# A change to a kernel

A Trainium2 kernel in raw Bass. Each change is traced through the code before it is run; then its result is given, and at the end why.

## The inputs

From the reference program:

~~~python
kernel_name = 'mk_vit_tower_d2_tok_img768_r4_dc9360'
~~~

The reference program's inputs, by name, type and shape:

~~~text
x: float32 [64, 3, 96, 96]
L0_tok_ln1_g: float32 [768]
L0_tok_ln1_b: float32 [768]
L0_tok_W: float32 [768, 192]
L0_tok_b: float32 [192]
L0_tok_ln2_g: float32 [192]
L0_tok_ln2_b: float32 [192]
L0_tok_cls_token: float32 [192]
L0_tok_pos_embed: float32 [1, 37, 192]
L0_attn_Wq: float32 [192, 256]
L0_attn_Wk: float32 [192, 256]
L0_attn_Wv: float32 [192, 256]
L0_attn_Wo: float32 [256, 192]
L0_attn_Wg: float32 [192, 192]
L0_ffn_phi: float32 [192, 64, 1]
L0_ffn_scale: float32 [1]
L0_ffn_w1: float32 [64, 192, 768]
L0_ffn_b1: float32 [64, 768]
L0_ffn_w2: float32 [64, 768, 192]
L0_ffn_b2: float32 [64, 192]
L1_attn_fc1_w: float32 [96, 192]
L1_attn_fc1_b: float32 [96]
L1_attn_convA_w: float32 [64, 96]
L1_attn_convA_b: float32 [64]
L1_attn_convB_w: float32 [96, 64]
L1_attn_convB_b: float32 [96]
L1_attn_qkv_w: float32 [288, 96]
L1_attn_qkv_b: float32 [288]
L1_attn_rpb: float32 [4, 9, 9]
L1_attn_proj_w: float32 [96, 96]
L1_attn_proj_b: float32 [96]
L1_attn_fc2_w: float32 [192, 96]
L1_attn_fc2_b: float32 [192]
L1_ffn_gate_w: float32 [8, 192]
L1_ffn_w13: float32 [8, 1024, 192]
L1_ffn_w2: float32 [8, 192, 512]
L1_ffn_norm_w: float32 [8, 192]
~~~

## The kernel

This version passes the check below. Parts that the changes do not touch are left out, as marked.

~~~python
from contextlib import ExitStack
import concourse.bass as bass
from concourse import mybir
from concourse.alu_op_type import AluOpType as ALU
import numpy as np
ACT = mybir.ActivationFunctionType
AX = mybir.AxisListType
F32 = mybir.dt.float32
I32 = mybir.dt.int32
B, C_IN, IMG, PATCH = 64, 3, 96, 16
NP_ = (IMG // PATCH) ** 2
S = NP_ + 1
# ... lines 13 to 16 left out
TP = GB * S
T = 22
# ... lines 19 to 27 left out
WN, CONV, NHN = 96, 64, 4
DN = WN // NHN
# ... lines 30 to 34 left out
VT = T + 4
VW = 32
PAIR = 2 * TP
EX, EH = 8, 512
# ... lines 39 to 49 left out
PACK_C = [("fc1", HALF, 2 * WN), ("conva", WN, CONV), ("convb", CONV, WN), ("wq", WN, WN), ("wk", WN, WN),
          ("wv", WN, WN), ("proj", NHN * VW, WN), ("fc2", WN, ED), ("bv", TP, WN), ("bfc2", TP, ED),
          ("bfc1", WN, 1), ("bconva", CONV, 1), ("bconvb", WN, 1), ("bq", WN, 1), ("bk", WN, 1), ("bproj", WN, 1),
          ("head", WN, NHN), ("router", HALF, 2 * EX), ("before", TP, TP), ("count", TP, SP_), ("number", TP, T), ("spare", SP_, NST), ("real", TP, T),
# ... lines 54 to 60 left out
def after(t, k):
    return not isinstance(t, int) or t >= k
def over_tiles(eng, stages, n, unroll=2, tail=0):
    lags = max(lag for lag, _ in stages)
    head = -(-(lags + 2) // unroll) * unroll
    stop = head + (n - tail - head) // unroll * unroll
    def turn(s):
        for lag, step in stages:
            if 0 <= s - lag < n:
                step(s - lag, (s - lag) % unroll)
    for s in range(head):
        turn(s)
    with eng.Fori(head, stop - unroll + 1, unroll) as i:
        for u in range(unroll):
            for lag, step in stages:
                step(i + (u - lag), (u - lag) % unroll)
    for s in range(stop, n + lags):
        turn(s)
def tower(nc, ins, rows_out, dbg=None, stop=99):
    with ExitStack() as ctx:
# ... lines 81 to 89 left out
        bank = [ctx.enter_context(nc.psum_tensor(f"bank{i}", [128, 512], F32)) for i in range(8)]
# ... lines 91 to 113 left out
        Cc = {name: of(cc, colC, name) for name in colC}
# ... lines 115 to 195 left out
        near = [sb(f"near{v}", [TP, NHN, KW]) for v in range(2)]
        bias = [sb(f"bias{v}", [TP, NHN, KW]) for v in range(4)]
        xg = sb("xg", [WN, XCOLS])
        kT = sb("kT", [WN, XCOLS])
        hp = [sb(f"hp{b}", [TP, 2, ED]) for b in range(2)]
        hpT = [sb(f"hpT{b}", [HALF, 2, PAIR]) for b in range(2)]
        fx = [sb(f"fx{b}", [WN, PAIR]) for b in range(2)]
        fa = [sb(f"fa{b}", [CONV, PAIR]) for b in range(2)]
        fs = [sb(f"fs{b}", [WN, PAIR]) for b in range(2)]
        vsrc = [sb(f"vsrc{b}", [WN, TP]) for b in range(2)]
        vn = [sb(f"vn{q}", [TP, NHN, VW]) for q in range(4)]
        vl = [sb(f"vl{i}", [TP, NHN, VW]) for i in range(3)]
        qx = [sb(f"qx{b}", [WN, NHN, TP]) for b in range(2)]
        nl = [sb(f"nl{q}", [TP, NHN, KW]) for q in range(4)]
        nm = [sb(f"nm{b}", [TP, NHN]) for b in range(2)]
        nn = [sb(f"nn{b}", [TP, NHN]) for b in range(2)]
        nsum = [sb(f"nsum{b}", [TP, NHN]) for b in range(2)]
        nr = [sb(f"nr{b}", [TP, NHN]) for b in range(2)]
        pTa = [sb(f"pTa{b}", [TP, NHN, 2, TP]) for b in range(2)]
        pTb = [sb(f"pTb{b}", [S, NHN, TP]) for b in range(2)]
        noT = [sb(f"noT{b}", [NHN * VW, TP]) for b in range(2)]
        nz = [sb(f"nz{b}", [WN, TP]) for b in range(2)]
# ... lines 218 to 276 left out
        s_fv = sem("value_source_copied")
        s_fV = sem("value_product")
        s_fVc = sem("values_stored")
        s_nQ = sem("query_product")
        s_nq = sem("queries_spread")
        s_nS = sem("near_scores")
# ... lines 283 to 288 left out
        s_nA = sem("near_av")
        s_nr = sem("near_reciprocal")
        s_nw = sem("near_weights_normalized")
        s_noc = sem("near_oT_copied")
# ... lines 293 to 396 left out
        def embed_sp(sp):
# ... lines 398 to 405 left out
            over_tiles(sp, [(0, load_x)], T, unroll=4)
            sp.dma_start(cb[:], ins["cb"]).then_inc(s_cbi, 16)
            sp.dma_start(cc[:], ins["cc"]).then_inc(s_cci, 16)
        def embed_pool(pool):
# ... lines 410 to 417 left out
            over_tiles(pool, [(0, gain)], T)
# ... lines 419 to 421 left out
        def h_norm_constants(dve, layer):
# ... lines 423 to 434 left out
            nc.vector.reciprocal(hrs[:], hsd[:]).then_inc(s_ln, 1)
        def attention_act(act):
# ... lines 437 to 449 left out
            def values(t, b):
# ... lines 451 to 455 left out
            over_tiles(act, [(0, copy_hT), (1, features), (1, values)], T)
        def embed_act(act):
# ... lines 458 to 468 left out
            over_tiles(act, [(0, std_x), (2, std_y)], T)
        def embed_dve(dve):
# ... lines 471 to 491 left out
            def shift(t, q):
                b = q % 2
                dve.wait_ge(s_xsd, t + 1)
                nc.vector.reciprocal(xrs[b][:], xsd[b][:]).then_inc(s_xrs, 1)
# ... lines 496 to 511 left out
            def norm_y(t, q):
                b = q % 2
                dve.wait_ge(s_ysd, t + 1)
                nc.vector.reciprocal(yrs[b][:], ysd[b][:]).then_inc(s_yrs, 1)
# ... lines 516 to 522 left out
            over_tiles(dve, [(0, stats_x), (1, shift), (2, bias_y), (3, norm_y), (4, stats_h)], T, unroll=4)
        def attention_dve(dve):
# ... lines 525 to 545 left out
            def normalize_out(t, b):
# ... lines 547 to 549 left out
                nc.vector.reciprocal(rden[b][:], den[b][:]).then_inc(s_bd, 1)
# ... lines 551 to 554 left out
            def residual(t, b):
# ... lines 556 to 561 left out
            over_tiles(dve, [(0, normalize), (3, mask), (2, feature), (4, residual), (3, normalize_out)], T)
        def embed_pe(pe):
# ... lines 564 to 580 left out
            over_tiles(pe, [(0, product)], T, unroll=4)
        def attention_pe(pe):
# ... lines 583 to 611 left out
            def values(t, b):
# ... lines 613 to 630 left out
            over_tiles(pe, [(0, transpose_h), (2, scores), (1, products), (3, project), (2, values)], T)
        def dispatch_act(act):
# ... lines 633 to 643 left out
            def exps(t, q):
# ... lines 645 to 658 left out
            over_tiles(act, [(0, copy_T), (1, exps), (3, store)], T, unroll=4)
        def dispatch_dve(dve):
# ... lines 661 to 663 left out
            nc.vector.reciprocal(phinv[:], phinv[:]).then_inc(s_ph, 1)
# ... lines 665 to 677 left out
            nc.vector.reciprocal(hnorm[:], hnorm[:]).then_inc(s_ph, 1)
# ... lines 679 to 698 left out
            def weights(t, q):
                b = q % 2
                dve.wait_ge(s_cce, t + 1)
                nc.vector.reciprocal(crec[b][:], csum[b][:]).then_inc(s_ccr, 1)
# ... lines 703 to 707 left out
                nc.vector.reciprocal(drec[b][:], dsum[b][:]).then_inc(s_cds, 1)
# ... lines 709 to 712 left out
            def spread(t, q):
# ... lines 714 to 718 left out
            over_tiles(dve, [(0, normalize), (3, spread), (1, maxima), (1, weights)], T, unroll=4)
        def dispatch_pe(pe):
# ... lines 721 to 734 left out
            def logits(t, q):
# ... lines 736 to 759 left out
            over_tiles(pe, [(1, logits), (0, transpose_x), (3, inputs), (2, transpose_d)], T, unroll=4)
        def experts_sp(sp):
            def load(p, q):
                if isinstance(p, int) and p == RING // 2:
# ... lines 764 to 774 left out
            over_tiles(sp, [(0, load), (RING, store)], NPAIR, unroll=RING)
        def experts_pool(pool):
# ... lines 777 to 782 left out
            over_tiles(pool, [(0, stage)], NPAIR, unroll=RING)
        def experts_act(act):
# ... lines 785 to 800 left out
            over_tiles(act, [(0, copy_h), (1, gelu), (2, output)], NPAIR, unroll=RING)
        def hidden_bank(b, part):
            return bank[2 * b + part][:, 0:HB // 2 * 128].rearrange("p (j k) -> p j k", j=HB // 2)
        def experts_dve(dve):
# ... lines 805 to 821 left out
            over_tiles(dve, [(0, copy_h), (1, bias)], NPAIR, unroll=RING)
        def experts_pe(pe):
# ... lines 824 to 841 left out
                if after(p, 1):
                    pe.wait_ge(s_db, p)
                for j in range(HB):
                    k = j % (HB // 2) * 128
                    last = nc.tensor.transpose(bank[4 + j // (HB // 2)][:, k:k + 128], eh[b][:, j, :], ident)
                last.then_inc(s_dt, 1)
            def output(p, q):
                b = q % 2
                pe.wait_ge(s_w2[q], 16 // RING * (p - q) + 16)
                pe.wait_ge(s_dg, p + 1)
                if after(p, 2):
                    pe.wait_ge(s_do, p - 1)
                for j in range(HB):
                    for e in range(2):
                        last = nc.tensor.matmul(bank[6 + b][e * B:(e + 1) * B, 0:ED], eg[b][:, j, e, :], w2s[q][:, e, j, :], start=(j == 0), stop=(j == HB - 1))
                last.then_inc(s_dy, 1)
            over_tiles(pe, [(0, hidden), (1, transposes), (2, output)], NPAIR, unroll=RING)
        def combine_sp(sp):
            for b in range(2):
                sp.wait_ge(s_eo[b], 16 * NPAIR // 2)
            def load(t, q):
                if after(t, 4):
                    sp.wait_ge(s_ey, t - 3)
                m = t * GB
                sp.dma_start(e1[q][0:NE], ys_of[:, bass.ds(m, 1), :]).then_inc(s_w1[q], 16)
                if not (isinstance(t, int) and t == T - 1):
                    sp.dma_start(e1[q][NE:2 * NE], ys_of[:, bass.ds(m + 1, 1), :]).then_inc(s_w1[q], 16)
                    sp.dma_start(e2[q][:], ys_of[:, bass.ds(m + 2, 1), :]).then_inc(s_w1[q], 16)
            over_tiles(sp, [(0, load)], T, unroll=4, tail=1)
        def combine_pool(pool):
            def bias(t, q):
                pool.wait_ge(s_w1[q], 12 * (t - q) + n_w1 + (48 if not (isinstance(t, int) and t == T - 1) else 16))
                nc.gpsimd.tensor_tensor(e1[q][:], e1[q][:], Bc["b2r"], ALU.add)
                nc.gpsimd.tensor_tensor(e2[q][:], e2[q][:], Bc["b2r"][0:NE], ALU.add).then_inc(s_eb, 1)
            over_tiles(pool, [(0, bias)], T, unroll=4, tail=1)
        def combine_act(act):
            def copy(t, b):
                act.wait_ge(s_eT, t + 1)
                if after(t, 2):
                    act.wait_ge(s_ey, t - 1)
                nc.scalar.copy(c1[b][:], bank[6][:, 0:TP]).then_inc(s_eTa, 1)
            over_tiles(act, [(0, copy)], T)
        def combine_dve(dve):
            def spread(t, b):
                if after(t, 2):
                    dve.wait_ge(s_eT, t - 1)
                nc.vector.tensor_tensor(cw[b][:], ce[:, t, :].unsqueeze(1).to_broadcast([TP, GB, NE]), image.unsqueeze(2).to_broadcast([TP, GB, NE]), ALU.mult).then_inc(s_ecw, 1)
            def copy(t, b):
                dve.wait_ge(s_eT, t + 1)
                if after(t, 2):
                    dve.wait_ge(s_ey, t - 1)
                nc.vector.tensor_copy(c2[b][:], bank[7][0:NE, 0:TP]).then_inc(s_eTd, 1)
            def residual(t, b):
                dve.wait_ge(s_ey, t + 1)
                nc.vector.tensor_tensor(h[:, t, :], h[:, t, :], bank[b][0:TP, 0:ED], ALU.add).then_inc(s_h, 1)
                dve.wait_ge(s_h, 2 * T + t + 1)
                nc.vector.bn_stats(hst[:, t, :], h[:, t, :]).then_inc(s_hst, 1)
            over_tiles(dve, [(0, spread), (1, copy), (2, residual)], T)
        def combine_pe(pe):
            pe.wait_ge(s_do, NPAIR)
            def transposes(t, q):
                b = q % 2
                pe.wait_ge(s_ecw, t + 1)
                if after(t, 1):
                    pe.wait_ge(s_eTa, t)
                    pe.wait_ge(s_eTd, t)
                spread = cw[b][:].rearrange("p g n -> p (g n)")
                nc.tensor.transpose(bank[6][:, 0:TP], spread[:, 0:128], ident[0:TP, 0:TP])
                nc.tensor.transpose(bank[7][0:NE, 0:TP], spread[:, 128:3 * NE], ident[0:TP, 0:TP]).then_inc(s_eT, 1)
            def product(t, q):
                b = q % 2
                pe.wait_ge(s_eTa, t + 1)
                pe.wait_ge(s_eTd, t + 1)
                pe.wait_ge(s_eb, t + 1)
                if after(t, 2):
                    pe.wait_ge(s_h, 2 * T + t - 1)
                nc.tensor.matmul(bank[b][0:TP, 0:ED], c1[b][:], e1[q][:], start=True, stop=False)
                nc.tensor.matmul(bank[b][0:TP, 0:ED], c2[b][:], e2[q][:], start=False, stop=True).then_inc(s_ey, 1)
            over_tiles(pe, [(0, transposes), (1, product)], T, unroll=4)
        def value_columns(j):
# ... lines 922 to 928 stand in the diff
            sp.dma_start(masks[:], ins["masks"]).then_inc(s_nin, 16)
            for v in range(2):
                sp.dma_start(near[v][:], ins["near"][v]).then_inc(s_nin, 16)
            for b in range(2):
                sp.dma_start(w13[b][:], ins["w13"][b]).then_inc(s_w13[b], 16)
                sp.dma_start(w2r[b][:], ins["w2r"][b]).then_inc(s_w2r[b], 16)
        def near_pool(pool):
            pool.wait_ge(s_ey, T)
            nc.gpsimd.memset(xg[:, 0:PADR * S], 0.0)
            nc.gpsimd.memset(xg[:, XCOLS - PADR * S:XCOLS], 0.0)
            nc.gpsimd.memset(kT[:, 0:PADR * S], 0.0)
            nc.gpsimd.memset(kT[:, XCOLS - PADR * S:XCOLS], 0.0)
            for v in vn + vl:
                last = nc.gpsimd.memset(v[:], 0.0)
            last.then_inc(s_pad, 1)
            def add_normalized(p, b):
                pool.wait_ge(s_hn, 2 * T + 2 * p + 2)
                nc.gpsimd.tensor_tensor(h[:, bass.ds(2 * p, 2), :], h[:, bass.ds(2 * p, 2), :], hp[b][:], ALU.add).then_inc(s_ha, 1)
            over_tiles(pool, [(0, add_normalized)], T // 2)
            pool.wait_ge(s_ha, T // 2)
            pool.wait_ge(s_fg, T // 2)
            def source(j):
                if after(j, 2):
                    pool.wait_ge(s_fV, j - 1)
                nc.gpsimd.tensor_copy(vsrc[j % 2 if isinstance(j, int) else source.b][:], xg[:, bass.ds(value_columns(j), TP)]).then_inc(s_fv, 1)
            def sources(t, q):
                source.b = q % 2
                for j in value_tiles(t):
                    source(j)
            def normalize_w(t, q):
                b = q % 2
                pool.wait_ge(s_nr, t + 1)
                nc.gpsimd.tensor_tensor(nl[q][:], nl[q][:], nr[b][:].unsqueeze(2).to_broadcast([TP, NHN, KW]), ALU.mult).then_inc(s_nw, 1)
            def residual(t, q):
                b = q % 2
# ... lines 964 to 969 stand in the diff
            def copy_T(p, b):
                act.wait_ge(s_hTr, 2 * T + p + 1)
                if after(p, 2):
                    act.wait_ge(s_f1, p - 1)
                nc.scalar.copy(hpT[b][:], bank[0][0:HALF, 0:2 * PAIR].rearrange("p (c q) -> p c q", c=2)).then_inc(s_hTc, 1)
            def conva(p, b):
                act.wait_ge(s_fA, p + 1)
                if after(p, 2):
                    act.wait_ge(s_fB, p - 1)
                nc.scalar.activation(fa[b][:], bank[2][0:CONV, 0:PAIR], ACT.Identity, bias=Cc["bconva"]).then_inc(s_fAc, 1)
            def gelu(p, b):
                act.wait_ge(s_fs, p + 1)
                nc.scalar.activation(xg[:, bass.ds(PADR * S + p * PAIR, PAIR)], fs[b][:], ACT.Gelu).then_inc(s_fg, 1)
            over_tiles(act, [(0, copy_T), (2, conva), (3, gelu)], T // 2)
        def near_dve(dve):
            h_norm_constants(dve, 2)
            dve.wait_ge(s_ln, 15)
            dve.wait_ge(s_cci, 16)
            dve.wait_ge(s_pad, 1)
            def normalize(p, b):
                if after(p, 2):
                    dve.wait_ge(s_hTr, 2 * T + p - 1)
                    dve.wait_ge(s_ha, p - 1)
                for i in range(2):
                    last = nc.vector.tensor_scalar(hp[b][:, i, :], h[:, 2 * p + i, :], hmean[:, bass.ds(2 * p + i, 1)], hrs[:, bass.ds(2 * p + i, 1)], ALU.subtract, ALU.mult)
                last.then_inc(s_hn, 2)
            def fc1(p, b):
                dve.wait_ge(s_f1, p + 1)
                if after(p, 2):
                    dve.wait_ge(s_fs, p - 1)
                    dve.wait_ge(s_fA, p - 1)
                nc.vector.tensor_scalar(fx[b][:], bank[1][0:WN, 0:PAIR], Cc["bfc1"], None, ALU.add).then_inc(s_f1c, 1)
            def convb(p, b):
                dve.wait_ge(s_fB, p + 1)
                if after(p, 2):
                    dve.wait_ge(s_fg, p - 1)
                nc.vector.scalar_tensor_tensor(out=fs[b][:], in0=bank[3][0:WN, 0:PAIR], scalar=Cc["bconvb"], in1=fx[b][:], op0=ALU.add, op1=ALU.add).then_inc(s_fs, 1)
            def keys(p, b):
                dve.wait_ge(s_fK, p + 1)
                nc.vector.tensor_scalar(kT[:, bass.ds(PADR * S + p * PAIR, PAIR)], bank[4][0:WN, 0:PAIR], Cc["bk"], None, ALU.add).then_inc(s_fKc, 1)
            over_tiles(dve, [(0, normalize), (3, convb), (1, fc1), (4, keys)], T // 2)
            dve.wait_ge(s_nin, 48)
            for v in range(4):
                last = nc.vector.tensor_tensor(bias[v][:], near[v == 3][:], masks[:, v, :].unsqueeze(1).to_broadcast([TP, NHN, KW]), ALU.add)
            last.then_inc(s_nb, 1)
            dve.wait_ge(s_nb, 1)
# ... lines 1016 to 1031 stand in the diff
                if after(t, 2):
                    dve.wait_ge(s_ne, t - 1)
                if after(t, 4):
                    dve.wait_ge(s_nT, t - 3)
                for head in range(NHN):
                    dve.wait_ge(s_nS, 4 * t + head + 1)
                    nc.vector.memset(tick[:, head:head + 1], 0.0)
                    nc.vector.tensor_tensor_reduce(nl[q][:, head, :], bank[1 + head % 2][0:TP, 0:KW], bias[v][:, head, :], 1.0, -3.0e38, ALU.add, ALU.max, nm[b][:, head:head + 1]).then_inc(s_nl, 1)
                dve.wait_ge(s_nl, 4 * t + 4)
                nc.vector.tensor_scalar(nn[b][:], nm[b][:], -1.0, None, ALU.mult).then_inc(s_nm, 1)
            def reciprocal(t, q):
                b = q % 2
                dve.wait_ge(s_ne, t + 1)
                if after(t, 2):
                    dve.wait_ge(s_nw, t - 1)
                nc.vector.reciprocal(nr[b][:], nsum[b][:]).then_inc(s_nr, 1)
            def copy_w(t, q):
                b = q % 2
                dve.wait_ge(s_nT, t + 1)
                if after(t, 2):
                    dve.wait_ge(s_nA, t - 1)
                nc.vector.tensor_copy(pTa[b][:, 2:4], bank[4][0:TP, 0:4 * TP].rearrange("p (h c q) -> p h c q", h=2, c=2)).then_inc(s_nTd, 1)
            def residual(t, q):
                b = q % 2
                dve.wait_ge(s_nF, t + 1)
                dve.wait_ge(s_nh2, t + 1)
# ... lines 1058 to 1064 stand in the diff
                act.wait_ge(s_nm, t + 1)
                if after(t, 2):
                    act.wait_ge(s_nr, t - 1)
                for head in range(NHN):
                    last = nc.scalar.activation(nl[q][:, head, :], nl[q][:, head, :], ACT.Exp, bias=nn[b][:, head:head + 1], accum_out=nsum[b][:, head:head + 1])
                last.then_inc(s_ne, 1)
            def copy_w(t, q):
                b = q % 2
                act.wait_ge(s_nT, t + 1)
                if after(t, 2):
                    act.wait_ge(s_nA, t - 1)
                nc.scalar.copy(pTa[b][:, 0:2], bank[3][0:TP, 0:4 * TP].rearrange("p (h c q) -> p h c q", h=2, c=2))
                nc.scalar.copy(pTb[b][:], bank[5][0:S, 0:4 * TP].rearrange("p (h q) -> p h q", h=NHN)).then_inc(s_nTa, 1)
            def copy_o(t, q):
                b = q % 2
                act.wait_ge(s_nA, t + 1)
                if after(t, 2):
                    act.wait_ge(s_nP, t - 1)
                nc.scalar.copy(noT[b][:], bank[6][:, 0:TP]).then_inc(s_noc, 1)
            def proj(t, q):
                b = q % 2
                act.wait_ge(s_nP, t + 1)
# ... lines 1087 to 1093 stand in the diff
            def transpose_h(p, b):
                pe.wait_ge(s_hn, 2 * T + 2 * p + 2)
                if after(p, 1):
                    pe.wait_ge(s_hTc, 2 * T + p)
                for c in range(2):
                    for i in range(2):
                        last = nc.tensor.transpose(bank[0][0:HALF, c * PAIR + i * TP:c * PAIR + (i + 1) * TP], hp[b][:, i, c * HALF:(c + 1) * HALF], ident[0:TP, 0:TP])
                last.then_inc(s_hTr, 1)
            def fc1(p, b):
                pe.wait_ge(s_hTc, 2 * T + p + 1)
                if after(p, 1):
                    pe.wait_ge(s_f1c, p)
                for c in range(2):
                    last = nc.tensor.matmul(bank[1][0:WN, 0:PAIR], Cc["fc1"][:, c * WN:(c + 1) * WN], hpT[b][:, c, :], start=(c == 0), stop=(c == 1))
                last.then_inc(s_f1, 1)
            def conva(p, b):
                pe.wait_ge(s_f1c, p + 1)
                if after(p, 1):
                    pe.wait_ge(s_fAc, p)
                nc.tensor.matmul(bank[2][0:CONV, 0:PAIR], Cc["conva"], fx[b][:], start=True, stop=True).then_inc(s_fA, 1)
            def convb(p, b):
                pe.wait_ge(s_fAc, p + 1)
                if after(p, 1):
                    pe.wait_ge(s_fs, p)
                nc.tensor.matmul(bank[3][0:WN, 0:PAIR], Cc["convb"], fa[b][:], start=True, stop=True).then_inc(s_fB, 1)
            def keys(p, b):
                pe.wait_ge(s_fg, p + 1)
                if after(p, 1):
                    pe.wait_ge(s_fKc, p)
                nc.tensor.matmul(bank[4][0:WN, 0:PAIR], Cc["wk"], xg[:, bass.ds(PADR * S + p * PAIR, PAIR)], start=True, stop=True).then_inc(s_fK, 1)
            over_tiles(pe, [(3, convb), (0, transpose_h), (1, fc1), (2, conva), (4, keys)], T // 2)
            pe.wait_ge(s_fKc, T // 2)
            pe.wait_ge(s_hTc, 2 * T + T // 2)
# ... lines 1127 to 1142 stand in the diff
                for head in heads:
                    if after(t, 1) or head >= 2:
                        pe.wait_ge(s_nl, 4 * t + head - 1)
                    nc.tensor.matmul(bank[1 + head % 2][0:TP, 0:KW], qx[q % 2][:, head, :], kT[:, bass.ds(first, KW)], start=True, stop=True).then_inc(s_nS, 1)
            def transpose_w(t, q):
                pe.wait_ge(s_nw, t + 1)
                if after(t, 1):
                    pe.wait_ge(s_nTa, t)
                    pe.wait_ge(s_nTd, t)
                for head in range(NHN):
                    for c in range(2):
                        k = (head % 2 * 2 + c) * TP
                        nc.tensor.transpose(bank[3 + head // 2][0:TP, k:k + TP], nl[q][:, head, c * TP:(c + 1) * TP], ident[0:TP, 0:TP])
                    last = nc.tensor.transpose(bank[5][0:S, head * TP:(head + 1) * TP], nl[q][:, head, 2 * TP:KW], ident[0:TP, 0:TP])
                last.then_inc(s_nT, 1)
            def values_out(t, q):
                b = q % 2
# ... lines 1160 to 1167 stand in the diff
                    for head in range(NHN):
                        p = pTa[b][:, head, i, :] if i < 2 else pTb[b][:, head, :]
                        v = tiles[i][:, head, :] if i < 2 else tiles[i][0:S, head, :]
                        last = nc.tensor.matmul(bank[6][head * VW:(head + 1) * VW, 0:TP], v, p, start=(i == 0), stop=(i == 2))
                last.then_inc(s_nA, 1)
            def proj(t, q):
                pe.wait_ge(s_noc, t + 1)
                if after(t, 1):
                    pe.wait_ge(s_h, 3 * T + t)
                nc.tensor.matmul(bank[7][0:WN, 0:TP], Cc["proj"], noT[q % 2][:], start=True, stop=True).then_inc(s_nP, 1)
            def fc2(t, q):
                pe.wait_ge(s_nz, t + 1)
                nc.tensor.matmul(bank[7][0:TP, 0:ED], nz[q % 2][:], Cc["fc2"], start=True, stop=True).then_inc(s_nF, 1)
            over_tiles(pe, [(0, query), (3, values), (1, lambda t, q: scores(t, q, (0, 1))), (5, proj),
                            (1, lambda t, q: scores(t, q, (2, 3))), (3, transpose_w), (5, fc2), (4, values_out)], T, unroll=4, tail=2)
        def route_act(act):
            h_std(act, 3)
            act.wait_ge(s_ph, 9 + 2)
            nc.scalar.activation(zrt[:], zsq[:], ACT.Sqrt, bias=eps6[:], scale=4.0).then_inc(s_hsd, 1)
            def copy_T(t, b):
                act.wait_ge(s_hTr, 5 * T // 2 + t + 1)
                if after(t, 2):
                    act.wait_ge(s_gl, t - 1)
                nc.scalar.copy(hnT[b][:], bank[0][0:HALF, 0:2 * TP].rearrange("p (c q) -> p c q", c=2)).then_inc(s_hTc, 1)
            over_tiles(act, [(0, copy_T)], T)
            act.wait_ge(s_rt, 1)
            nc.scalar.activation(wexp[:], wdif[:], ACT.Exp).then_inc(s_re, 1)
        def route_pe(pe):
            def transpose_h(t, b):
                pe.wait_ge(s_hn, 3 * T + t + 1)
                if after(t, 1):
                    pe.wait_ge(s_hTc, 5 * T // 2 + t)
                for c in range(2):
                    last = nc.tensor.transpose(bank[0][0:HALF, c * TP:(c + 1) * TP], hn[b][:, c * HALF:(c + 1) * HALF], ident[0:TP, 0:TP])
                last.then_inc(s_hTr, 1)
            def router(t, b):
                pe.wait_ge(s_hTc, 5 * T // 2 + t + 1)
                for c in range(2):
                    last = nc.tensor.matmul(bank[1][0:TP, bass.ds(t * EX, EX)], hnT[b][:, c, :], Cc["router"][:, c * EX:(c + 1) * EX], start=(c == 0), stop=(c == 1))
                last.then_inc(s_gl, 1)
            over_tiles(pe, [(0, transpose_h), (1, router)], T)
            pe.wait_ge(s_rt, 2)
            marks = hots[:].rearrange("p t e -> p (t e)")
            nc.tensor.matmul(bank[2][0:TP, 0:T * EX], Cc["before"], marks, start=True, stop=True)
            nc.tensor.matmul(bank[3][0:TP, 0:T * EX], ones[0:TP, 0:TP], marks, start=True, stop=True).then_inc(s_rp, 1)
            def slots(t, b):
                pe.wait_ge(s_oh, t + 1)
                for k in range(2):
                    last = nc.tensor.matmul(bank[4][0:SP_, 0:2 * NST], ohp[b][:, k, :], ohc[b][:, k, :], start=isinstance(t, int) and t == 0 and k == 0, stop=isinstance(t, int) and t == T - 1 and k == 1)
                last.then_inc(s_ohp, 1)
            over_tiles(pe, [(0, slots)], T, tail=1)
        def route_dve(dve):
            h_norm_constants(dve, 3)
            dve.wait_ge(s_ln, 20)
            nc.vector.memset(eps6[:], 1e-6)
            nc.vector.tensor_tensor(zsq[:], hvar[:], hrs[:], ALU.mult).then_inc(s_ph, 1)
            dve.wait_ge(s_ph, 9 + 1)
            nc.vector.tensor_tensor(zsq[:], zsq[:], hrs[:], ALU.mult).then_inc(s_ph, 1)
            dve.wait_ge(s_hsd, 5)
            nc.vector.reciprocal(zs[:], zrt[:]).then_inc(s_ph, 1)
            dve.wait_ge(s_ph, 9 + 3)
            nc.vector.scalar_tensor_tensor(out=zs[:], in0=zs[:], scalar=2.0, in1=hrs[:], op0=ALU.mult, op1=ALU.mult).then_inc(s_ph, 1)
            dve.wait_ge(s_ph, 9 + 4)
            def normalize(t, b):
                if after(t, 2):
                    dve.wait_ge(s_hTr, 5 * T // 2 + t - 1)
                nc.vector.tensor_scalar(hn[b][:], h[:, t, :], hmean[:, bass.ds(t, 1)], hrs[:, bass.ds(t, 1)], ALU.subtract, ALU.mult).then_inc(s_hn, 1)
                nc.vector.tensor_scalar(zk[:, t, :], h[:, t, :], hmean[:, bass.ds(t, 1)], zs[:, bass.ds(t, 1)], ALU.subtract, ALU.mult).then_inc(s_gz, 1)
            over_tiles(dve, [(0, normalize)], T)
            per_row = lambda a: a.unsqueeze(2).to_broadcast([TP, T, EX])
            index = Cc["count"][:, 0:EX].unsqueeze(1).to_broadcast([TP, T, EX])
            real = Cc["real"].unsqueeze(1).to_broadcast([TP, 2, T])
            dve.wait_ge(s_gl, T)
            logits = bank[1][0:TP, 0:T * EX].rearrange("p (t e) -> p t e", e=EX)
            r = 0
            for k in range(2):
                lg = lg2[:] if k else logits
                nc.vector.tensor_reduce(top[:, k, :], lg, AX.X, ALU.max).then_inc(s_r, 1)
                dve.wait_ge(s_r, r + 1)
                if k == 1:
# ... lines 1248 to 1257 left out
                if k == 0:
                    nc.vector.scalar_tensor_tensor(out=lg2[:], in0=hot[:, 0], scalar=-1e30, in1=logits, op0=ALU.mult, op1=ALU.add).then_inc(s_r, 1)
# ... lines 1260 to 1263 left out
            nc.vector.tensor_tensor(hots[:], hots[:], per_row(Cc["real"]), ALU.mult).then_inc(s_rt, 1)
# ... lines 1265 to 1301 left out
            nc.vector.reciprocal(wts[:, 0, :], wsum[:]).then_inc(s_r, 1)
# ... lines 1303 to 1307 left out
            def marks(t, b):
                if after(t, 2):
                    dve.wait_ge(s_ohp, t - 1)
                for k in range(2):
                    nc.vector.tensor_scalar(ohp[b][:, k, :], Cc["count"], prow[:, k, bass.ds(t, 1)], None, ALU.is_equal)
                    tile_of = (Cc["count"][:, 0:NST], col[:, k, bass.ds(t, 1)])
                    nc.vector.tensor_scalar(ohc[b][:, k, 0:NST], *tile_of, Cc["number"][:, bass.ds(t, 1)], ALU.is_equal, ALU.mult)
                    last = nc.vector.tensor_scalar(ohc[b][:, k, NST:2 * NST], *tile_of, wts[:, k, bass.ds(t, 1)], ALU.is_equal, ALU.mult)
                last.then_inc(s_oh, 1)
            over_tiles(dve, [(0, marks)], T)
            dve.wait_ge(s_ohp, T)
            number = bank[4][0:SP_, 0:NST]
            nc.vector.scalar_tensor_tensor(out=empty[:], in0=number, scalar=0.5, in1=Cc["spare"], op0=ALU.is_lt, op1=ALU.mult)
# ... lines 1321 to 1336 left out
            over_tiles(dve, [(0, own_rows)], T)
# ... lines 1338 to 1377 left out
        def routed_pe(pe):
# ... lines 1379 to 1410 left out
            over_tiles(pe, [(1, gate_up), (0, transposes), (1, outputs)], EX)
        def routed_act(act):
            def store_z(e, b):
                for g in range(2):
# ... lines 1415 to 1418 left out
                    nc.scalar.activation(zT[b][:, 0, g * HS:(g + 1) * HS], bank[0][0:HALF, 0:HS], ACT.Copy, scale=Cc["gain"][:, bass.ds(e, 1)]).then_inc(s_zc[0], 1)
# ... lines 1420 to 1432 left out
            over_tiles(act, [(1, silu), (0, store_z), (1, copy_y)], EX)
        def routed_dve(dve):
            def store_z(e, b):
                for g in range(2):
# ... lines 1437 to 1439 left out
                    nc.vector.tensor_scalar(zT[b][:, 1, g * HS:(g + 1) * HS], bank[1][0:HALF, 0:HS], Cc["gain"][:, bass.ds(e + EX, 1)], None, ALU.mult).then_inc(s_zc[1], 1)
# ... lines 1441 to 1454 left out
            over_tiles(dve, [(1, hidden), (0, store_z), (1, copy_y)], EX)
# ... lines 1456 to 1534 left out
def lay_out(i):
# ... lines 1536 to 1568 left out
    masks, near = np.zeros((TP, 4, KW), np.float32), np.zeros((2, TP, NHN, KW), np.float32)
    rpb = f["L1_attn_rpb"]
    for v, (q0, k0) in enumerate([(0, -PADR), (GB, GB - PADR), ((T - 2) * GB, (T - 2) * GB - PADR), ((T - 1) * GB, B - WIN)]):
# ... lines 1572 to 1576 left out
        if v in (1, 3):
            dr, dt = kr - qr[:, None] + WIN - 1, ktok[None] - tok[:, None] + WIN - 1
            ok = (dr >= 0) & (dr < 2 * WIN - 1) & (dt >= 0) & (dt < 2 * WIN - 1)
            for n in range(NHN):
                near[v // 2, :, n] = np.where(ok, rpb[n][np.where(ok, dr, 0), np.where(ok, dt, 0)], 0)
    qkv, bqkv = f["L1_attn_qkv_w"], f["L1_attn_qkv_b"]
    cc = pack_rows(PACK_C, {
        "fc1": chunks(f["L1_attn_fc1_w"].T), "conva": f["L1_attn_convA_w"].T, "convb": f["L1_attn_convB_w"].T,
        "wq": qkv[0:WN].T, "wk": qkv[WN:2 * WN].T, "wv": qkv[2 * WN:].T,
        "proj": np.pad(f["L1_attn_proj_w"].T.reshape(NHN, DN, WN), ((0, 0), (0, VW - DN), (0, 0))).reshape(NHN * VW, WN),
        "fc2": f["L1_attn_fc2_w"].T, "bv": rows(bqkv[2 * WN:], TP), "bfc2": rows(f["L1_attn_fc2_b"], TP),
        "bfc1": col(f["L1_attn_fc1_b"]), "bconva": col(f["L1_attn_convA_b"]), "bconvb": col(f["L1_attn_convB_b"]),
        "bq": col(bqkv[0:WN]), "bk": col(bqkv[WN:2 * WN]), "bproj": col(f["L1_attn_proj_b"]),
        "head": (np.arange(WN)[:, None] // DN == np.arange(NHN)[None, :]).astype(np.float32) * np.float32(DN ** -0.5),
# ... lines 1591 to 1619 left out
~~~

## The check

Each version is built for the chip and then run in the instruction-level simulator with its race detector on. The run must end, and the outputs must be finite and agree with the reference within bounds. A version can fail by a data race, a semaphore race, a deadlock, NaN or inf, wrong values, a read of memory that it has not written, or a refusal by the build. The simulator fills memory that was never written with NaN and refuses most reads of bytes that still belong to an earlier tile. The race detector takes semaphore waits and drains, with what follows from them, as order. Queue order serves between TensorE's matmuls and transposes, except in the row-tile case below; on another engine it does not order a compute instruction's write after an earlier compute instruction's read, whatever the distance. It also counts as data races, when nothing orders them, two engines on one PSUM bank and 32-partition quadrant, reads included; two matmuls from different row tiles of one tiling mode into one bank and quadrant; and two Pool instructions in which different Q7 cores both read or both write the same 16 partitions, the cores being counted from each operand's start partition. A wait on an engine's compute instruction covers its earlier compute instructions. Most reads of SBUF or PSUM bytes last written under another tensor's name are refused, padding included.

## Change 1, to the kernel above

~~~diff
--- before.py
+++ after.py
@@ -922,7 +922,7 @@
             return j * TP if not isinstance(j, int) or j <= T else (B - WIN + PADR) * S + (j - T - 1) * TP
         def value_tiles(t):
             if isinstance(t, int):
-                return {0: [0, 1, 2], T - 1: [T + 1, T + 2, T + 3]}.get(t, [t + 2])
+                return [T + 1, T + 2, T + 3] if t == T - 1 else [t + 2]
             return [t + 2]
         def near_sp(sp):
             sp.wait_ge(s_ey, T)
@@ -964,6 +964,8 @@
                 if after(t, 2):
                     pool.wait_ge(s_h, 3 * T + t - 1)
                 nc.gpsimd.tensor_tensor(h2[b][:], h[:, t, :], Cc["bfc2"], ALU.add).then_inc(s_nh2, 1)
+            for j in range(2):
+                source(j)
             over_tiles(pool, [(2, sources), (2, normalize_w), (5, residual)], T, unroll=4, tail=2)
         def near_act(act):
             h_std(act, 2)
@@ -1016,16 +1018,21 @@
             def spread(t, q):
                 b = q % 2
                 dve.wait_ge(s_nQ, t + 1)
+                if after(t, 3):
+                    dve.wait_ge(s_fV, t)
                 if after(t, 2):
                     dve.wait_ge(s_nS, 4 * t - 4)
                 nc.vector.scalar_tensor_tensor(out=qx[b][:], in0=bank[0][0:WN, 0:TP].unsqueeze(1).to_broadcast([WN, NHN, TP]), scalar=Cc["bq"], in1=Cc["head"].unsqueeze(2).to_broadcast([WN, NHN, TP]), op0=ALU.add, op1=ALU.mult).then_inc(s_nq, 1)
+            def value(j, dst):
+                dve.wait_ge(s_fV, j + 1)
+                nc.vector.tensor_tensor(dst[:, :, 0:DN], bank[0][0:TP, 128:128 + WN].rearrange("p (h d) -> p h d", h=NHN), Cc["bv"].rearrange("p (h d) -> p h d", h=NHN), ALU.add).then_inc(s_fVc, 1)
             def values(t, q):
+                if after(t, 2):
+                    dve.wait_ge(s_nA, t - 1)
                 for i, j in enumerate(value_tiles(t)):
-                    dst = vl[i] if isinstance(t, int) and t == T - 1 else vn[(q + 2 if len(value_tiles(t)) == 1 else j) % 4]
-                    dve.wait_ge(s_fV, j + 1)
-                    if after(j, 4):
-                        dve.wait_ge(s_nA, j - 3 if isinstance(j, int) and j <= T else t - 1)
-                    nc.vector.tensor_tensor(dst[:, :, 0:DN], bank[6][0:TP, 128:128 + WN].rearrange("p (h d) -> p h d", h=NHN), Cc["bv"].rearrange("p (h d) -> p h d", h=NHN), ALU.add).then_inc(s_fVc, 1)
+                    value(j, vl[i] if isinstance(t, int) and t == T - 1 else vn[(q + 2) % 4])
+            for j in range(2):
+                value(j, vn[j])
             def logits(t, q):
                 b = q % 2
                 v = {0: 0, T - 2: 2, T - 1: 3}.get(t, 1) if isinstance(t, int) else 1
@@ -1058,7 +1065,7 @@
                 nc.vector.tensor_tensor(h[:, t, :], bank[7][0:TP, 0:ED], h2[b][:], ALU.add).then_inc(s_h, 1)
                 dve.wait_ge(s_h, 3 * T + t + 1)
                 nc.vector.bn_stats(hst[:, t, :], h[:, t, :]).then_inc(s_hst, 1)
-            over_tiles(dve, [(0, spread), (2, reciprocal), (3, values), (1, logits), (3, copy_w), (5, residual)], T, unroll=4, tail=2)
+            over_tiles(dve, [(4, copy_w), (2, reciprocal), (1, logits), (3, values), (0, spread), (5, residual)], T, unroll=4, tail=2)
         def near_act2(act):
             def exps(t, q):
                 b = q % 2
@@ -1087,7 +1094,7 @@
                 if after(t, 2):
                     act.wait_ge(s_nF, t - 1)
                 nc.scalar.activation(nz[b][:], bank[7][0:WN, 0:TP], ACT.Identity, bias=Cc["bproj"]).then_inc(s_nz, 1)
-            over_tiles(act, [(5, copy_o), (5, proj), (1, exps), (3, copy_w)], T, unroll=4, tail=2)
+            over_tiles(act, [(5, copy_o), (4, copy_w), (5, proj), (1, exps)], T, unroll=4, tail=2)
         def near_pe(pe):
             pe.wait_ge(s_cci, 16)
             pe.wait_ge(s_h, 2 * T + T)
@@ -1127,16 +1134,23 @@
             def query(t, q):
                 if after(t, 1):
                     pe.wait_ge(s_nq, t)
+                if after(t, 4):
+                    pe.wait_ge(s_fVc, t - 1)
+                elif t == 0:
+                    pe.wait_ge(s_fVc, 2)
                 nc.tensor.matmul(bank[0][0:WN, 0:TP], Cc["wq"], xg[:, bass.ds(PADR * S + t * TP, TP)], start=True, stop=True).then_inc(s_nQ, 1)
+            def value(j, b):
+                pe.wait_ge(s_fv, j + 1)
+                if after(j, 1):
+                    pe.wait_ge(s_fVc, j)
+                nc.tensor.matmul(bank[0][0:TP, 128:128 + WN], vsrc[b][:], Cc["wv"], start=True, stop=True).then_inc(s_fV, 1)
             def values(t, q):
+                if isinstance(t, int) and t + 3 >= T:
+                    pe.wait_ge(s_nq, T)
                 for j in value_tiles(t):
-                    pe.wait_ge(s_fv, j + 1)
-                    if after(j, 1):
-                        pe.wait_ge(s_fVc, j)
-                    if after(t, 2):
-                        pe.wait_ge(s_noc, t - 1)
-                    b = (j if isinstance(j, int) else q) % 2
-                    nc.tensor.matmul(bank[6][0:TP, 128:128 + WN], vsrc[b][:], Cc["wv"], start=True, stop=True).then_inc(s_fV, 1)
+                    value(j, (j if isinstance(j, int) else q) % 2)
+            for j in range(2):
+                value(j, j)
             def scores(t, q, heads):
                 first = (B - WIN + PADR) * S if isinstance(t, int) and t == T - 1 else t * TP
                 pe.wait_ge(s_nq, t + 1)
@@ -1160,8 +1174,7 @@
                 pe.wait_ge(s_nTa, t + 1)
                 pe.wait_ge(s_nTd, t + 1)
                 tiles = vl if isinstance(t, int) and t == T - 1 else [vn[(q + i) % 4] for i in range(3)]
-                made = VT if isinstance(t, int) and t >= T - 2 else t + 4
-                pe.wait_ge(s_fVc, made)
+                pe.wait_ge(s_fVc, VT if isinstance(t, int) and t == T - 1 else t + 3)
                 if after(t, 1):
                     pe.wait_ge(s_noc, t)
                 for i in range(3):
~~~

### Trace

1. The diff, hunk by hunk.
 - `value_tiles`: tile 0 now yields `[2]` instead of `[0, 1, 2]`; tile T-1 keeps three.
 - Pool: `source(0)` and `source(1)` precede the loop (`vsrc`, `s_fv`).
 - DVE: `spread` gains a wait on `s_fV >= t` for t >= 3. `value` reads bank 0 columns 128:224 instead of bank 6. The `s_nA` wait is rewritten. Values 0 and 1 precede the loop. `copy_w` moves from lag 3 to 4, and the stage order changes.
 - ACT: `copy_w` moves to lag 4, after `copy_o`.
 - PE: `query` gains `s_fVc` waits. The value product goes to bank 0 and loses its `s_noc` wait. Products 0 and 1 precede the loop, and late tiles wait for `s_nq >= T`.
 - `values_out`: the `s_fVc` threshold becomes t + 3, or VT for the last tile.

2. Constants. S = 37, and `image` broadcast as [TP, GB, NE] with spread columns 128:3*NE gives GB = 3, so TP = 111. T = 22, VT = 26. Value tiles: 0, 1 in the prologue, 2..22 from t = 0..20, then 23, 24, 25. That makes 26 increments of `s_fv`, `s_fV` and `s_fVc`, which equals VT. With largest lag 5 and unroll 4, head = 8 and stop = 8 + (22-2-8)//4*4 = 20. Symbolic PE `values` therefore covers t = 5..16, and integer calls cover the rest.

3. Bank 0 at the start. Query occupies columns 0:111 and value columns 128:224, on overlapping quadrants of one bank. Can PE write either while DVE reads the other? In the prologue, product 0 is added by DVE, product 1 waits `s_fVc >= 1`, and `query(0)` waits `s_fVc >= 2`. Both reads are therefore over. `query(1)`, `query(2)` and `query(3)` wait `s_nq` 1, 2, 3, and no value product occurs in turns 0..2. Earlier ACT reads of bank 0 are covered by `pe.wait_ge(s_hTc, 2 * T + T // 2)`.

4. Bank 0 in turn 3. PE issues `query(3)`, then `values(0)`, which is product 2. That product waits `s_fv >= 3` and `s_fVc >= 2`, but not spread 3. Can spread 3 be reading then? It waits `s_nQ >= 4` and also `s_fV >= 3`, which is the completion of product 2. It reads only after the write. The next write, `query(4)`, waits `s_nq >= 4` and `s_fVc >= 3`, so both spread 3 and value add 2 have finished.

5. Bank 0 in a middle turn, s = 12. `query(12)` waits `s_nq >= 12` and `s_fVc >= 11`; the latter is value 10, the product of turn 11. Product 11 follows with `s_fVc >= 11`. DVE's value add waits `s_fV >= 12`, and spread 12 waits the same. `query(13)` waits `s_nq >= 13` and `s_fVc >= 12`. All alternation closes.

6. Bank 0 at the end. Turn 21: `query(21)`, product 20, and spread 21 waits `s_fV >= 21`. Turn 22 has no query; `values(19)` satisfies t + 3 >= 22 and waits `s_nq >= 22`, so the last spread is over. Products 22..25 each wait `s_fVc >= j`. Does a `start=True` in bank 0 damage the other columns? The Trainium skill's PSUM page says it clears written bits, not data; neither product accumulates afterwards. Both contract over 96 partitions, so the row tile is the same.

7. Bank 6 lost the DVE reader and the value product. `values_out` waits `s_noc >= t`, and only `copy_o` reads it after `s_nA`. Dropping the `s_noc` wait from the product exposes nothing, because the product no longer touches bank 6.

8. `vsrc`. `source(j)` writes slot j % 2 after `s_fV >= j - 1`, meaning product j-2 is done. Symbolic q is t % 4, and j = t + 2 has the same parity; PE picks the same slot. The prologue sources follow `pool.wait_ge(s_fg, T // 2)`, and the left padding of `xg` is Pool's own memset, which the earlier `pool.wait_ge(s_ha, T // 2)` covers. Closed.

9. `vn`. Value j goes to `vn[j % 4]`: prologue 0 and 1, then `(q + 2) % 4`. Value t + 2 replaces t - 2, last read by `values_out(t - 2)`; `dve.wait_ge(s_nA, t - 1)` is that completion. For t = 0 and 1 the slots hold only Pool's zeros, ordered by `s_pad`. `values_out(t)` needs tiles t..t+2, that is t + 3 additions: t = 0 gives 3, t = 20 gives 23. The last waits 26 and reads `vl`. Exact.

10. `copy_w` at lag 4. Does `pTa[b]` get overwritten early? Both copies wait `s_nA >= t - 1`, so `values_out(t - 2)` is complete. `transpose_w(t)` still waits `s_nTa >= t` and `s_nTd >= t` before rewriting banks 3, 4 and 5.

11. Can the new order deadlock? In turn s, DVE runs `copy_w(s-4)`, needing `transpose_w(s-4)` from PE turn s-1. `reciprocal(s-2)` needs exps of ACT turn s-1. `logits(s-1)` needs scores from PE turn s, behind `query(s)` (DVE turn s-1 results) and product s-1 (Pool turn s-1). Between the score pairs PE `proj(s-5)` needs `copy_o(s-5)`, which ACT issues first and which needs `values_out(s-5)` of PE turn s-1. `values(s-3)` needs the same `values_out` and product s-1. `spread(s)` needs `query(s)`, product s-1 and scores s-2. PE `transpose_w(s-3)` needs `copy_w(s-4)` on both engines, issued before any dependency on that transpose. `residual(s-5)` needs `fc2(s-5)` and Pool's residual, whose Pool turn needs only product s-2 and `reciprocal(s-2)`. No backward edge appears.

12. Does the triple tile at the end break this? Pool turn 23 runs `source(25)`, needing product 23 of PE turn 24, before Pool residual 18. PE turn 23 needs `copy_w(19)`, `s_fVc >= 22`, and `proj(18)` needs DVE residual 17. Product 23 needs value add 22, which DVE does before residual 18. So product 23 goes ahead, `source(25)` completes, Pool residual 18 runs, and DVE reaches turn 24. Product 24 then waits for value add 23, whose DVE turn needs `copy_w(20)` and `s_nA >= 20`, both from earlier PE turns. No cycle.

13. Remaining same-engine points. `nm` and `nn` reuse stays behind `s_ne >= t - 1`, which implies `s_nm`. `nl` reuse waits `s_nT >= t - 3`. `qx` waits `s_nS >= 4 * t - 4`. Route's first PE write to bank 0 waits `s_hn`, incremented after DVE's whole near loop. The moved PSUM operand is fp32 read by DVE with one PSUM input, which is legal.

14. Forecast. The riskiest access is the value product in bank 0 against DVE's read of the query product. It is closed by `dve.wait_ge(s_fV, t)` in `spread`, by the `s_nq` and `s_fVc` waits in `query`, and by `s_nq >= T` at the end. No fault was met, and a pass is expected.

Verdict before the run: it passes the check (chance of passing: 88 in 100).

### Result

The version passed the check.

## Why change 1 passed

A near version failed with a data race:

~~~text
PsumBankConflict: PSUM bank conflict (core 0): PE WRITE(bank0) and the earlier DVE READ(bank0) both use PSUM bank 0, partitions 0-31, and nothing orders them: the earlier instruction is DVE instruction #1422 and engine PE is only synchronized with DVE instructions through #1421.
[cut]
~~~

From that version to this one:

~~~diff
--- before.py
+++ after.py
@@ -1146,4 +1146,6 @@
                 nc.tensor.matmul(bank[0][0:TP, 128:128 + WN], vsrc[b][:], Cc["wv"], start=True, stop=True).then_inc(s_fV, 1)
             def values(t, q):
+                if isinstance(t, int) and t + 3 >= T:
+                    pe.wait_ge(s_nq, T)
                 for j in value_tiles(t):
                     value(j, (j if isinstance(j, int) else q) % 2)
~~~

The risky place is bank 0, which now holds the query product in columns 0:111 and the value product in columns 128:224. DVE reads both. Through turn 21, each `query(t)` from t = 1 waits `s_nq >= t`, so the previous `spread` has finished before PE writes the bank again, and `spread(t)` for t >= 3 waits `s_fV >= t`, the product of the same turn.

Turn 22 has no query. There `values(19)` issues product 21, whose own waits are `s_fv >= 22` and `s_fVc >= 21`. The latter is value add 20, which DVE issues just before `spread(21)` in turn 21. `scores` also waits `s_nq`, but PE issues it after `values` in that turn. Without the added lines nothing orders product 21 after `spread(21)`'s read. The line `pe.wait_ge(s_nq, T)` under `t + 3 >= T` closes it.

The near version lacks exactly those two lines. Its message has PE synchronized through DVE #1421 while #1422 reads bank 0; likely these are value add 20 and `spread(21)`. The columns are disjoint, but the check counts two engines on one bank and quadrant, and the Trainium skill's PSUM page says such pairs raise an error whichever bytes they touch. A chip run: not run.

The trace in hindsight. The forecast was right. Step 6 decided it: it saw that turn 22 has no query and that `s_nq >= 22` ends the last `spread`; steps 4 and 5 supply the alternation before that.

Step 11 is false where it says Pool's turn "needs only product s-2 and `reciprocal(s-2)`". Pool's `residual` also has `pool.wait_ge(s_h, 3 * T + t - 1)`, which for t = s-5 is DVE `residual(s-7)`. That belongs to turn s-2, so still no cycle.

Step 13's route order rests on left-out lines that assemble the engine programs. The pass settles, in the simulator, the deadlock doubts of steps 11 and 12.

To carry over. When two products with different readers share a PSUM bank and one product's loop stage ends earlier, check the first turn without it: the wait that ordered the other product's write after the last read may have gone with it.
